# A change to a kernel

A Trainium2 kernel in Tile. Each change is traced through the code before it is run; then its result is given, and at the end why.

## The inputs

From the reference program:

~~~python
kernel_name = 'mk_decoder_preln_d4_seqx_r8_8dcc5b'
~~~

The reference program's inputs, by name, type and shape:

~~~text
x: float32 [4, 512, 128]
ctx_1024: float32 [4, 77, 128]
mask_BxS2_bk0: bool [4, 77]
L0_attn_W_attn: float32 [128, 384]
L0_attn_b_attn: float32 [384]
L0_attn_W_proj: float32 [128, 128]
L0_attn_b_proj: float32 [128]
L0_attn_temperature: float32 [1]
L0_xattn_Wk: float32 [128, 128]
L0_xattn_Wv: float32 [128, 128]
L0_xattn_bv: float32 [128]
L0_xattn_Wq: float32 [128, 128]
L0_xattn_bq: float32 [128]
L0_xattn_Wo: float32 [128, 128]
L0_xattn_bo: float32 [128]
L0_ffn_gate_w: float32 [16, 128]
L0_ffn_gate_bias: float32 [16]
L0_ffn_Wg: float32 [16, 64, 128]
L0_ffn_Wu: float32 [16, 64, 128]
L0_ffn_Wd: float32 [16, 128, 64]
L0_ffn_Ws_g: float32 [128, 128]
L0_ffn_Ws_u: float32 [128, 128]
L0_ffn_Ws_d: float32 [128, 128]
L1_attn_wq: float32 [128, 128]
L1_attn_wk: float32 [128, 128]
L1_attn_wv: float32 [128, 128]
L1_attn_wo: float32 [128, 128]
L1_attn_bo: float32 [128]
L1_xattn_w_sim: float32 [384]
L1_xattn_b_sim: float32 [1]
L1_xattn_W_qv: float32 [512, 128]
L1_xattn_b_qv: float32 [128]
L1_ffn_router_w: float32 [64, 128]
L1_ffn_e_bias: float32 [64]
L1_ffn_gate_w: float32 [64, 128, 64]
L1_ffn_up_w: float32 [64, 128, 64]
L1_ffn_down_w: float32 [64, 64, 128]
L1_ffn_sh_gate_w: float32 [128, 256]
L1_ffn_sh_up_w: float32 [128, 256]
L1_ffn_sh_down_w: float32 [256, 128]
L2_attn_W: float32 [128, 384]
L2_xattn_rms_scale: float32 [128]
L2_xattn_q_w: float32 [4, 128, 32]
L2_xattn_kv_w: float32 [2, 1, 128, 32]
L2_xattn_out_w: float32 [4, 32, 128]
L2_ffn_Wq: float32 [16, 128, 64]
L2_ffn_Wk: float32 [16, 128, 64]
L2_ffn_Wv: float32 [16, 8, 128, 64]
L2_ffn_Wo: float32 [16, 8, 64, 128]
L2_ffn_Wsel_v: float32 [16, 8, 128]
L2_ffn_Wsel_o: float32 [16, 8, 128]
L2_ffn_ln1_g: float32 [128]
L2_ffn_ln1_b: float32 [128]
L2_ffn_ln2_g: float32 [128]
L2_ffn_ln2_b: float32 [128]
L2_ffn_W1: float32 [128, 512]
L2_ffn_b1: float32 [512]
L2_ffn_W2: float32 [512, 128]
L2_ffn_b2: float32 [128]
L3_attn_Wq: float32 [128, 128]
L3_attn_Wk: float32 [128, 128]
L3_attn_Wv: float32 [128, 128]
L3_xattn_w_q: float32 [128, 1024]
L3_xattn_w_k: float32 [128, 1024]
L3_xattn_w_v: float32 [128, 1024]
L3_xattn_w_o: float32 [1024, 128]
L3_ffn_gate_w: bfloat16 [32, 128]
L3_ffn_bias: float32 [32]
L3_ffn_W1: bfloat16 [32, 128, 64]
L3_ffn_W3: bfloat16 [32, 128, 64]
L3_ffn_W2: bfloat16 [32, 64, 128]
L3_ffn_sw1: bfloat16 [64, 128]
L3_ffn_sw3: bfloat16 [64, 128]
L3_ffn_sw2: bfloat16 [128, 64]
~~~

## The kernel

This version passes the check below. Parts that the changes do not touch are left out, as marked.

~~~python
import math
from contextlib import ExitStack
import numpy as np
import concourse.bacc as bacc
import concourse.bass as bass
import concourse.tile as tile
from concourse import bass_isa, mybir
from concourse.bass_utils import run_bass_kernel_spmd
from concourse.masks import make_identity
F32 = mybir.dt.float32
BF16 = mybir.dt.bfloat16
U8 = mybir.dt.uint8
AF = mybir.ActivationFunctionType
ALU = mybir.AluOpType
AX = mybir.AxisListType
PSUM = bass.MemoryType.PSUM
P = 128
B, S, D = 4, 512, 128
NT = B * S // P
TB = S // P
L = 77
BIG = 1.0e30
PAD = -3.0e38
FILL = -2.3819763e38
UNITS = 8
class Pack:
    def __init__(self):
        self.parts, self.at, self.n = [], {}, 0
    def add(self, name, a):
        a = np.asarray(a)
        a = a.reshape(a.shape[0], -1)
        self.at[name] = (a.shape[0], self.n, a.shape[1])
        self.parts.append(a)
        self.n += a.shape[1]
    def array(self):
        out = np.zeros((P, self.n), self.parts[0].dtype)
        for (rows, at, cols), a in zip(self.at.values(), self.parts):
            out[:rows, at : at + cols] = a
        return out
def col(v):
    return np.asarray(v).reshape(-1, 1)
def row(v):
    return np.asarray(v).reshape(1, -1)
def rep(v):
    v = np.asarray(v).reshape(1, -1)
    return np.broadcast_to(v, (P, v.shape[1]))
def pairs_in(w):
    return np.asarray(w).transpose(1, 0, 2)
def pairs_out(w):
    w = np.asarray(w)
    e, i, d = w.shape
    return w.reshape(e // 2, 2 * i, d).transpose(1, 0, 2)
def expert_packs(packs, stage, wg, wu, wd, sg, su, sd):
    n, i = wd.shape[1], sg.shape[1]
    units = [(wg.reshape(P, n, P)[:, u], wu.reshape(P, n, P)[:, u], wd[:, u]) for u in range(n)]
    units += [(sg[:, c : c + P], su[:, c : c + P], sd[c : c + P]) for c in range(0, i, P)]
    parts = -(-len(units) // UNITS)
    for k in range(parts):
        p = packs[f"{stage}.{k}"] = Pack()
        for u in range(k * len(units) // parts, (k + 1) * len(units) // parts):
            for name, a in zip("gud", units[u]):
                whole = np.zeros((P, P), a.dtype)
                whole[: a.shape[0], : a.shape[1]] = a
                p.add(f"{name}{u}", whole)
def rope_tables(pos, half, timescale_exp):
    ang = pos.astype(np.float32)[None, :] / timescale_exp.astype(np.float32)[:, None]
    return np.cos(ang).astype(np.float32), np.sin(ang).astype(np.float32)
def pack_all(inp):
# ... lines 69 to 83 left out
    one, zero = np.ones((32, S), f32), np.zeros((32, S), f32)
    p.add("cos", np.tile(np.concatenate([c, c, one]), (2, 1)))
    p.add("sin", np.tile(np.concatenate([-s, s, zero]), (2, 1)))
# ... lines 87 to 107 left out
    both, pos = np.zeros((P, 4 * P), f32), np.zeros((34, S), f32)
# ... lines 109 to 157 left out
    turn = np.concatenate([np.arange(16, 32), np.arange(16)])
# ... lines 159 to 162 left out
    p.add("k", np.tile(kw, (1, 4)))
    p.add("kr", np.tile(kw[:, turn], (1, 4)))
    p.add("v", np.tile(vw, (1, 4)))
# ... lines 166 to 168 left out
    for n, pos in (("q", np.arange(L, L + S)), ("k", np.arange(L))):
# ... lines 170 to 172 left out
        p.add("cos" + n, np.tile(np.concatenate([c, c]), (4, 1)))
        p.add("sin" + n, np.tile(np.concatenate([-s, s]), (4, 1)))
# ... lines 175 to 177 left out
    for hp in range(8):
# ... lines 179 to 217 left out
    def __init__(self, t, at):
        self.t, self.at = t, at
    def __getitem__(self, name):
        rows, at, cols = self.at[name]
        return self.t[:rows, at : at + cols]
class Net:
    BUFS = 4
    def __init__(self, ctx, tc, packs, dram, stages):
# ... lines 226 to 229 left out
        self.turn = 0
        nc = self.nc
        pool = lambda name, bufs, **kw: ctx.enter_context(tc.tile_pool(name=name, bufs=bufs, **kw))
# ... lines 233 to 235 left out
        self.ps = pool("ps", 6, space=PSUM)
        self.pacc = pool("pacc", 2, space=PSUM)
        k = self.keep
        self.x = k.tile([P, NT, D], F32, name="x")
        self.xn = k.tile([P, NT, D], F32, name="xn")
        self.xT = k.tile([P, NT * P], F32, name="xT")
# ... lines 242 to 245 left out
        self.ident = k.tile([P, P], F32, name="ident")
        make_identity(nc, self.ident)
        self.ones = k.tile([P, P], F32, name="ones")
        nc.gpsimd.memset(self.ones, 1.0)
        self.identb = k.tile([P, P], BF16, name="identb")
        nc.vector.tensor_copy(self.identb, self.ident)
        self.causal = k.tile([P, P], BF16, name="causal")
# ... lines 253 to 257 left out
        self.eps = k.tile([P, 2], F32, name="eps")
        nc.gpsimd.memset(self.eps[:, 0:1], 1e-5)
        nc.gpsimd.memset(self.eps[:, 1:2], 1e-6)
    def load(self, name, pool, tag):
        at, n = self.packs[name]
        src = self.dram[name]
        t = pool.tile([P, n], F32, tag=tag, name="w_" + name.replace(".", "_"))
        cast = src.dtype != F32
        (self.nc.gpsimd if cast else self.nc.sync).dma_start(t, src)
        return Weights(t, at)
    def take(self, name):
        assert self.queue[self.taken] == name
        self.taken += 1
        while len(self.loaded) < min(self.taken + self.BUFS - 2, len(self.queue)):
            self.loaded.append(self.load(self.queue[len(self.loaded)], self.wpool, "w"))
        return self.loaded[self.taken - 1]
    def mm(self, shape=(P, 512)):
        return self.ps.tile(list(shape), F32, tag="mm", name="mm")
    def acc(self, shape=(P, 512)):
        return self.pacc.tile(list(shape), F32, tag="acc", name="acc")
    def dot(self, out, *pairs):
        for i, (lhsT, rhs) in enumerate(pairs):
            self.nc.tensor.matmul(out, lhsT=lhsT, rhs=rhs, start=i == 0, stop=i == len(pairs) - 1)
    def move(self, out, in_):
        self.turn ^= 1
        if self.turn:
            self.nc.vector.tensor_copy(out, in_)
        else:
            self.nc.scalar.copy(out, in_)
    def transpose4(self, out, ins):
        r = ins[0].shape[1]
        t = self.mm()
        for j, a in enumerate(ins):
            self.nc.tensor.transpose(t[:r, j * P : j * P + a.shape[0]], a, self.ident)
        self.move(out, t[:r, : len(ins) * P])
    def tt(self, out, a, b, op):
        self.nc.vector.tensor_tensor(out, a, b, op)
    def add_rows(self, b, ps):
        xs = self.x[:, TB * b : TB * b + TB, :]
        self.tt(xs, xs, ps, ALU.add)
    def turned(self, yT):
        t = self.mm((P, TB, P))
        for j in range(TB):
            self.nc.tensor.transpose(t[:, j, :], yT[:, j * P : j * P + P], self.ident)
        return t
    def add_columns(self, b, yT):
        self.add_rows(b, self.turned(yT))
    def rsqrt(self, out, var, eps, scale=1.0):
        n = var.shape[0]
        self.nc.scalar.activation(out, var, AF.Sqrt, bias=eps[:n], scale=scale)
        self.nc.vector.reciprocal(out, out)
    def moments(self, src, n, pool, tag):
        nc = self.nc
        rows = src(0).shape[0]
        st = pool.tile([P, n, 6], F32, tag=tag + "st", name="st")
        mv = pool.tile([P, n, 2], F32, tag=tag + "mv", name="mv")
        for t in range(n):
            nc.vector.bn_stats(st[:rows, t, :], src(t))
            nc.vector.bn_aggr(mv[:rows, t, :], st[:rows, t, :])
        return mv
    def layernorm(self):
        nc = self.nc
        mv = self.moments(lambda t: self.x[:, t, :], NT, self.small, "ln")
        rstd = self.small.tile([P, NT], F32, tag="rstd", name="rstd")
        self.rsqrt(rstd, mv[:, :, 1], self.eps[:, 0:1])
        for t in range(NT):
            nc.vector.tensor_scalar(
                self.xn[:, t, :], self.x[:, t, :], mv[:, t, 0:1], rstd[:, t : t + 1],
                ALU.subtract, ALU.mult,
            )
        for b in range(B):
            self.transpose4(self.tokens(b), [self.xn[:, TB * b + j, :] for j in range(TB)])
    def tokens(self, b):
        return self.xT[:, b * S : (b + 1) * S]
    def tile_of(self, t):
        return self.xT[:, t * P : (t + 1) * P]
    def softmax(self, ps, n, pool):
        nc = self.nc
        m = pool.tile([P, n], F32, tag="sm_m", name="sm_m")
        nc.vector.tensor_reduce(m, ps, AX.X, ALU.max)
        e = pool.tile([P, n, L], F32, tag="sm_e", name="sm_e", bufs=3)
        self.tt(e, ps, m.unsqueeze(2).to_broadcast([P, n, L]), ALU.subtract)
        nc.scalar.activation(e, e, AF.Exp)
        s = pool.tile([P, n], F32, tag="sm_s", name="sm_s")
        nc.vector.tensor_reduce(s, e, AX.X, ALU.add)
        nc.vector.reciprocal(s, s)
        self.tt(e, e, s.unsqueeze(2).to_broadcast([P, n, L]), ALU.mult)
        return e
    def top2(self, v, pool, tag):
        lead, h = list(v.shape[:-1]), v.shape[-1] // 2
        def new(name, n):
            return pool.tile(lead + [n], F32, tag=f"{tag}{name}{n}", name=name)
# ... lines 350 to 362 left out
    def allowed_groups(self, sb, E, G, TG, pool):
# ... lines 364 to 367 left out
        gs = pool.tile([P, NT, G], F32, tag="gs", name="gs")
# ... lines 369 to 371 left out
        gt = pool.tile([P, NT, G, G], F32, tag="ggt", name="ggt")
        eq = pool.tile([P, NT, G, G], F32, tag="geq", name="geq")
# ... lines 374 to 379 left out
        rank = pool.tile([P, NT, G], F32, tag="rank", name="rank")
# ... lines 381 to 384 left out
    def logits(self, w, E):
        per = 512 // E
        for t0 in range(0, NT, per):
            n = min(per, NT - t0)
            ps = self.mm((P, n, E))
            for t in range(n):
                self.dot(ps[:, t, :], (self.tile_of(t0 + t), w))
            yield t0, n, ps
    def topk_weights(self, sb, sig, E, k, pool):
        nc = self.nc
        m8 = pool.tile([P, NT, 8], F32, tag="m8", name="m8")
# ... lines 396 to 399 left out
        hit = pool.tile([P, NT, E + 8], F32, tag="hit", name="hit")
        for t in range(NT):
            nc.vector.match_replace(hit[:, t, :], m8[:, t, :], sb[:, t, :], -PAD)
        w = pool.tile([P, NT, E], F32, tag="w", name="w")
        nc.vector.tensor_scalar(w, hit[:, :, :E], -PAD, None, ALU.is_equal)
        return w
    def scaled(self, w, E, pool, floor=None, eps=0.0, scale=1.0):
        nc = self.nc
        s = pool.tile([P, NT], F32, tag="wsum", name="wsum")
        nc.vector.tensor_reduce(s, w, AX.X, ALU.add)
        if floor is not None:
            nc.vector.tensor_scalar(s, s, floor, None, ALU.max)
        else:
            nc.vector.tensor_scalar(s, s, eps, None, ALU.add)
        nc.vector.reciprocal(s, s)
        if scale != 1.0:
            nc.vector.tensor_scalar(s, s, scale, None, ALU.mult)
        self.tt(w, w, s.unsqueeze(2).to_broadcast([P, NT, E]), ALU.mult)
    def transposed_weights(self, w, E, out, pool):
        nc = self.nc
        n = out.shape[0] // 3
        rest = pool.tile([P, NT, E], F32, name="w_rest")
        w3 = pool.tile([P, NT, E // n, 3, n], BF16, name="w3")
# ... lines 423 to 427 left out
        for g in range(E // n):
            for b in range(B):
                t = self.ps.tile([3 * n, S], BF16, tag="mm", name="mm")
# ... lines 431 to 436 left out
    def selector(self, n, pool):
        nc = self.nc
        s = pool.tile([3 * n, n], F32, name="sel_f")
        self.tt(s, self.ident[: 3 * n, :n], self.ident[: 3 * n, n : 2 * n], ALU.add)
        self.tt(s, s, self.ident[: 3 * n, 2 * n : 3 * n], ALU.add)
        sel = pool.tile([3 * n, n * 64], BF16, name="sel")
        nc.gpsimd.tensor_copy(
            sel.rearrange("e (n i) -> e n i", i=64), s.unsqueeze(2).to_broadcast([3 * n, n, 64])
        )
        return sel
    def experts(self, stage, E, cwT, sel):
        nc = self.nc
        names = [n for n in self.queue if n.startswith(stage) and n[-1].isdigit()]
        with self.tc.tile_pool(name="ex", bufs=3) as pool:
            y = pool.tile([P, B, S], F32, name="y", bufs=1)
            for name in names:
                W = self.take(name)
                units = [int(k[1:]) for k in W.at if k[0] == "g"]
                for b in range(B):
                    xb = self.tokens(b)
                    acc = self.acc()
                    for u in units:
# ... lines 459 to 461 left out
                        h = pool.tile([P, S], F32, tag="h", name="h")
# ... lines 463 to 478 left out
    def l0_attn(self):
        nc, tc = self.nc, self.tc
        W = self.take("l0_attn")
        with tc.tile_pool(name="a0", bufs=2) as pool:
            one = lambda shape, name, dt=F32: pool.tile(shape, dt, name=name, bufs=1)
# ... lines 484 to 500 left out
            for b in range(B):
# ... lines 502 to 509 left out
                den = pool.tile([P, TB, 16], F32, tag="den", name="den")
                y = pool.tile([P, 4, S], F32, tag="y", name="y", bufs=1)
                for g in range(4):
                    c = slice(g * P, g * P + P)
                    q = pool.tile([P, S], F32, tag="q", name="q")
                    k = pool.tile([P, S], F32, tag="k", name="k")
# ... lines 516 to 520 left out
                    eT = [pool.tile([P, TB, S], F32, tag=f"eT{j}", name="eT", bufs=1) for j in range(4)]
                    def score(i, j):
                        r, n = slice(32 * j, 32 * j + 32), (i + 1) * P
                        s = self.mm()
                        nc.tensor.matmul(s[:, :n], lhsT=q[r, i * P : n], rhs=k[r, :n], start=True, stop=False)
                        return s
                    def turn(e, i, j):
                        t = self.mm((P, TB, P))
                        for kt in range(i + 1):
                            nc.tensor.transpose(t[:, kt, :], e[:, kt * P : kt * P + P], self.ident)
                        self.move(eT[j][:, : i + 1, i * P : i * P + P], t[:, : i + 1, :])
                    waiting = []
                    for i in range(TB):
# ... lines 534 to 542 left out
                        for w in waiting:
                            turn(*w)
                        waiting = es
                    for w in waiting:
                        turn(*w)
# ... lines 548 to 556 left out
                d3 = pool.tile([P, TB, 3, 16], BF16, tag="d3", name="d3")
# ... lines 558 to 571 left out
    def in_three(self, out, w, pool, tag):
        nc = self.nc
        r, n = w.shape[1], w.shape[2]
        rest = pool.tile([P, r, n], F32, tag=tag, name=tag)
        nc.vector.tensor_copy(out[:, :, 0, :], w)
        self.tt(rest, w, out[:, :, 0, :], ALU.subtract)
        nc.vector.tensor_copy(out[:, :, 1, :], rest)
        self.tt(out[:, :, 2, :], rest, out[:, :, 1, :], ALU.subtract)
    def turned3(self, parts, pool):
        nc = self.nc
        n = 3 * parts.shape[3]
        t = self.ps.tile([n, S], BF16, tag="mm", name="mm")
        for j in range(TB):
            nc.tensor.transpose(t[:, j * P : j * P + P], parts[:, j].rearrange("p k n -> p (k n)"), self.identb)
        out = pool.tile([n, S], BF16, tag=f"turned{n}", name="turned")
        nc.scalar.copy(out, t)
        return out
    def staggered(self, items, first, second):
        waiting = []
        for item in items:
            waiting.append((first(*item), *item))
            if len(waiting) > 2:
                second(*waiting.pop(0))
        for w in waiting:
            second(*w)
    def in_groups(self, groups, first, second):
        waiting = []
        for group in groups:
            done = [(first(*item), *item) for item in group]
            for w in waiting:
                second(*w)
            waiting = done
        for w in waiting:
            second(*w)
    def exps(self, s, den, pool, bufs=4):
        nc = self.nc
        n = s.shape[1]
        m = pool.tile([P, 1], F32, tag="at_m", name="at_m", bufs=bufs)
        nc.vector.tensor_reduce(m, s, AX.X, ALU.max, negate=True)
        e = pool.tile([P, S], F32, tag="at_e", name="at_e", bufs=bufs)
        nc.scalar.activation(e[:, :n], s, AF.Exp, bias=m, accum_out=den)
        return e[:, :n]
    def keys_first(self, e, pool):
        n = e.shape[1]
        eT = pool.tile([P, S], F32, tag="at_t", name="at_t", bufs=3)
        self.transpose4(eT[:, :n], [e[:, kt * P : kt * P + P] for kt in range(n // P)])
        return eT
    def project(self, b, yT, w, bias):
        ps = self.mm((P, TB, D))
        for j in range(TB):
            self.dot(ps[:, j, :], (yT[:, j * P : j * P + P], w), (self.ones[0:1, :], bias))
        self.add_rows(b, ps)
    def l0_xattn(self):
        nc, tc = self.nc, self.tc
        W = self.take("l0_xattn")
        scale = 1.0 / math.sqrt(D)
        with tc.tile_pool(name="x0", bufs=2) as pool:
            kT = pool.tile([P, B * L], F32, name="kT", bufs=1)
            vT = pool.tile([P, B * L], F32, name="vT", bufs=1)
# ... lines 631 to 636 left out
            vo = pool.tile([L, B, D], F32, name="vo", bufs=1)
# ... lines 638 to 641 left out
            for b in range(B):
                pq = self.mm()
                self.dot(pq, (W["Wq"], self.tokens(b)))
                q = pool.tile([P, S], F32, tag="q", name="q")
# ... lines 646 to 650 left out
                eT = pool.tile([L, S], F32, tag="eT", name="eT")
# ... lines 652 to 656 left out
    def l0_ffn(self):
        tc = self.tc
        E = 16
        W = self.take("l0_ffn.gate")
        with tc.tile_pool(name="f0", bufs=1) as pool:
            cwT = pool.tile([3 * E, 1, NT * P], BF16, name="cwT")
            sel = self.selector(E, pool)
            with tc.tile_pool(name="r0", bufs=1) as rp:
# ... lines 665 to 672 left out
    def scores(self, gate, bias, E, pool):
        nc = self.nc
        sig = pool.tile([P, NT, E], F32, tag="sig", name="sig")
        sb = pool.tile([P, NT, E + 8], F32, tag="sb", name="sb")
        nc.gpsimd.memset(sb[:, :, E:], PAD)
        for t0, n, ps in self.logits(gate, E):
            nc.scalar.activation(sig[:, t0 : t0 + n, :], ps, AF.Sigmoid)
        self.tt(sb[:, :, :E], sig, bias.unsqueeze(1).to_broadcast([P, NT, E]), ALU.add)
        return sig, sb
    def l1_attn(self):
        nc, tc = self.nc, self.tc
        W = self.take("l1_attn")
        with tc.tile_pool(name="a1", bufs=2) as pool:
            for b in range(B):
                pq = self.mm()
                self.dot(pq, (W["wq"], self.tokens(b)))
                q = pool.tile([P, S], F32, tag="q", name="q")
                self.elu1(q, pq, pool)
                kv = self.acc((P, D + 1))
                for j in range(TB):
                    xt = self.tile_of(TB * b + j)
# ... lines 694 to 696 left out
                    k = pool.tile([P, D], F32, tag="k", name="k")
                    self.elu1(k, pk[:, 0, :], pool)
                    v = pool.tile([P, D + 1], F32, tag="v", name="v")
                    nc.scalar.copy(v[:, :D], pk[:, 1, :])
                    nc.gpsimd.memset(v[:, D:], 1.0)
                    nc.tensor.matmul(kv, lhsT=k, rhs=v, start=j == 0, stop=j == TB - 1)
                m = pool.tile([P, D + 16], F32, tag="m", name="m")
                self.tt(m[:, :D], kv[:, :D], self.const["block"], ALU.mult)
                nc.vector.tensor_scalar(m[:, D:], self.const["block16"], kv[:, D : D + 1], None, ALU.mult)
                y = pool.tile([P, TB, 16, 8], F32, tag="y", name="y")
                for j0 in range(0, TB, 2):
                    po = self.mm((P, 2, D + 16))
                    for j in range(2):
                        self.dot(po[:, j, :], (q[:, (j0 + j) * P : (j0 + j + 1) * P], m))
                    den = pool.tile([P, 2, 16], F32, tag="den", name="den")
                    nc.vector.tensor_scalar(den, po[:, :, D:], 1e-6, None, ALU.add)
                    nc.vector.reciprocal(den, den)
                    for j in range(2):
                        self.tt(
                            y[:, j0 + j], po[:, j, :D].rearrange("p (h d) -> p h d", d=8),
                            den[:, j, :].unsqueeze(2).to_broadcast([P, 16, 8]), ALU.mult,
                        )
                yT = pool.tile([P, S], F32, tag="yT", name="yT")
                self.transpose4(yT, [y[:, j].rearrange("p h d -> p (h d)") for j in range(TB)])
                self.project(b, yT, W["wo"], W["bo"])
    def elu1(self, out, ps, pool):
        nc = self.nc
        n = ps.shape[1]
        e = pool.tile([P, S], F32, tag="elu", name="elu", bufs=3)
        nc.vector.tensor_scalar(e[:, :n], ps, 0.0, None, ALU.min)
        nc.scalar.activation(e[:, :n], e[:, :n], AF.Exp)
        nc.vector.scalar_tensor_tensor(out, ps, 0.0, e[:, :n], ALU.max, ALU.add)
    def l1_xattn(self):
        nc, tc = self.nc, self.tc
        W = self.take("l1_xattn")
        w = W["w"]
        W4 = [W["W"][:, i * D : (i + 1) * D] for i in range(4)]
        with tc.tile_pool(name="x1", bufs=2) as pool:
            r = pool.tile([P, B * L], F32, name="r", bufs=1)
            nc.vector.tensor_scalar(r, self.const["ctxT"], w[:, 2:3], w[:, 0:1], ALU.mult, ALU.add)
            dw = pool.tile([1, B * L], F32, name="dw", bufs=1)
# ... lines 738 to 740 left out
            for b in range(B):
                cb = slice(b * L, b * L + L)
                s = self.mm((P, TB, L))
                for j in range(TB):
                    self.dot(s[:, j, :], (self.tile_of(TB * b + j), r[:, cb]), (self.ones[0:1, :], dw[:, cb]))
                mx = pool.tile([P, TB], F32, tag="mx", name="mx")
                nc.vector.tensor_reduce(mx, s, AX.X, ALU.max)
                e = self.softmax(s, TB, pool)
                eT = pool.tile([L, S], F32, tag="eT", name="eT")
                self.transpose4(eT, [e[:, j, :] for j in range(TB)])
                ph = self.mm()
                self.dot(ph, (self.const["ctx"][:, b * D : (b + 1) * D], eT))
                hq = pool.tile([P, S], F32, tag="hq", name="hq")
                nc.scalar.copy(hq, ph)
                ehq = pool.tile([P, S], F32, tag="ehq", name="ehq")
                self.tt(ehq, self.tokens(b), hq, ALU.mult)
                m1 = pool.tile([P, 1], F32, tag="m1", name="m1")
                nc.vector.tensor_reduce(m1, mx, AX.X, ALU.max)
                mg = pool.tile([P, 1], F32, tag="mg", name="mg")
                nc.gpsimd.partition_all_reduce(mg, m1, P, bass_isa.ReduceOp.max)
                nc.vector.tensor_scalar(mx, mx, mg, None, ALU.subtract)
                nc.scalar.activation(mx, mx, AF.Exp)
                ph = self.mm((P, 2))
                self.dot(ph[:, 0:1], *[(self.xn[:, TB * b + j, :], mx[:, j : j + 1]) for j in range(TB)])
                self.dot(ph[:, 1:2], *[(self.ones, mx[:, j : j + 1]) for j in range(TB)])
                hc = pool.tile([P, 2], F32, tag="hc", name="hc")
                nc.vector.reciprocal(hc[:, 0:1], ph[:, 1:2])
                self.tt(hc[:, 1:2], hc[:, 0:1], ph[:, 0:1], ALU.mult)
                w14 = pool.tile([P, D], F32, tag="w14", name="w14")
                nc.vector.scalar_tensor_tensor(w14, W4[3], hc[:, 1:2], W4[0], ALU.mult, ALU.add)
                ps = self.mm((P, TB, D))
                for j in range(TB):
                    c = slice(j * P, j * P + P)
                    self.dot(
                        ps[:, j, :], (self.tile_of(TB * b + j), w14), (hq[:, c], W4[1]),
# ... lines 776 to 778 left out
    def l1_ffn(self):
        tc = self.tc
        E = 64
        W = self.take("l1_ffn.gate")
        with tc.tile_pool(name="f1", bufs=1) as pool:
            cwT = pool.tile([96, 2, NT * P], BF16, name="cwT")
            with tc.tile_pool(name="r1", bufs=1) as rp:
                sig, sb = self.scores(W["gate"], W["bias"], E, rp)
                self.allowed_groups(sb[:, :, :E], E, 8, 4, rp)
                w = self.topk_weights(sb, sig, E, 8, rp)
# ... lines 789 to 793 left out
    def l2_attn(self):
        nc, tc = self.nc, self.tc
        W = self.take("l2_attn")
        w = W["w"]
        with tc.tile_pool(name="a2", bufs=2) as pool:
            for b in range(B):
                xb = self.tokens(b)
                q = pool.tile([P, S], F32, tag="q", name="q")
                k = pool.tile([P, S], F32, tag="k", name="k")
                pq, pk = self.mm(), self.mm()
                self.dot(pq, (w[:, :D], xb))
                nc.scalar.mul(q, pq, 1.0 / math.sqrt(D))
                self.dot(pk, (w[:, D : 2 * D], xb))
                nc.vector.tensor_copy(k, pk)
                eT = pool.tile([P, TB, S], F32, tag="eT", name="eT")
                v = pool.tile([P, TB, D], F32, tag="v", name="v")
# ... lines 810 to 812 left out
                st = pool.tile([P, 3, TB], F32, tag="st", name="st")
                for j in range(TB):
                    s = self.mm()
                    self.dot(s, (k[:, j * P : j * P + P], q))
                    nc.vector.tensor_reduce(st[:, 0, j : j + 1], s, AX.X, ALU.max, negate=True)
                    nc.scalar.activation(
                        eT[:, j, :], s, AF.Exp, bias=st[:, 0, j : j + 1], accum_out=st[:, 1, j : j + 1]
                    )
                nc.vector.reciprocal(st[:, 2, :], st[:, 1, :])
                self.tt(v, pv, st[:, 2, :].unsqueeze(2).to_broadcast([P, TB, D]), ALU.mult)
                ps = self.acc((P, TB, D))
                for i in range(TB):
                    self.dot(ps[:, i, :], *[(eT[:, j, i * P : i * P + P], v[:, j, :]) for j in range(TB)])
                self.add_rows(b, ps)
    def l2_xattn(self):
        nc, tc = self.nc, self.tc
        W = self.take("l2_xattn")
        H = 4
        with tc.tile_pool(name="x2", bufs=2) as pool:
            one = lambda shape, name: pool.tile(shape, F32, name=name, bufs=1)
            s1 = one([P, 1], "s1")
            nc.vector.tensor_scalar(s1, W["rms"], 1.0, None, ALU.add)
            mask8 = pool.tile([P, B * L], U8, name="mask8", bufs=1)
            nc.sync.dma_start(mask8, self.dram["mask"])
            mask, fill = one([P, B, L], "mask"), one([P, B, L], "fill")
            nc.vector.tensor_copy(mask.rearrange("p b l -> p (b l)"), mask8)
            nc.vector.tensor_scalar(fill, mask, 1.0, -FILL, ALU.subtract, ALU.mult)
            def rms(src, n, name):
                rows = src(0).shape[0]
                mv = self.moments(src, n, pool, name)[:rows]
                r = one([P, n], name)[:rows]
                self.tt(r, mv[:, :, 0], mv[:, :, 0], ALU.mult)
                self.tt(r, r, mv[:, :, 1], ALU.add)
                self.rsqrt(r, r, self.eps[:, 1:2])
                return r
            ctx = self.const["ctx"].rearrange("l (b d) -> l b d", b=B)
            rc = rms(lambda b: ctx[:, b, :], B, "rc")
            cn = one([L, B, D], "cn")
            self.tt(cn, ctx, rc.unsqueeze(2).to_broadcast([L, B, D]), ALU.mult)
            pt = self.mm()
            for b in range(B):
                nc.tensor.transpose(pt[:, b * L : b * L + L], cn[:, b, :], self.ident[:L, :L])
            cT = one([P, B * L], "cT")
            nc.vector.tensor_scalar(cT, pt[:, : B * L], s1, None, ALU.mult)
# ... lines 857 to 861 left out
            view = lambda ps: ps[:, : B * L].rearrange("p (b l) -> p b l", b=B)
            wide = lambda name: W[name].unsqueeze(1).to_broadcast([P, B, L])
            self.tt(t1, view(pk), wide("cosk"), ALU.mult)
            self.tt(t2, view(pr), wide("sink"), ALU.mult)
            kb = one([P, B, H, L], "kb")
            nc.gpsimd.memset(kb, 0.0)
            for h in range(H):
                r = slice(32 * h, 32 * h + 32)
                self.tt(kb[r, :, h, :], t1[r], t2[r], ALU.add)
            vT = one([P, B * L], "vT")
            self.move(vT, pv[:, : B * L])
            vo = one([L, B, H, D], "vo")
            for b in range(B):
                for h in range(H):
                    r = slice(32 * h, 32 * h + 32)
                    po = self.mm((P, D))
                    self.dot(po[:L], (vT[r, b * L : b * L + L], W["o"][r, :]))
                    self.move(vo[:, b, h, :], po[:L])
            rx = rms(lambda t: self.xn[:, t, :], NT, "rx")
            for b in range(B):
                xr = pool.tile([P, TB, D], F32, tag="xr", name="xr")
                self.tt(
                    xr, self.xn[:, TB * b : TB * b + TB, :],
                    rx[:, TB * b : TB * b + TB].unsqueeze(2).to_broadcast([P, TB, D]), ALU.mult,
                )
                pt = self.mm((P, TB, P))
                for j in range(TB):
                    nc.tensor.transpose(pt[:, j, :], xr[:, j, :], self.ident)
                xrT = pool.tile([P, S], F32, tag="xrT", name="xrT")
                nc.vector.tensor_scalar(xrT, pt.rearrange("p j t -> p (j t)"), s1, None, ALU.mult)
                pq, pr = self.mm(), self.mm()
                self.dot(pq, (W["q"], xrT))
                self.dot(pr, (W["qr"], xrT))
                q = pool.tile([P, S], F32, tag="q", name="q")
                q2 = pool.tile([P, S], F32, tag="q2", name="q2")
                self.tt(q, pq, W["cosq"], ALU.mult)
                self.tt(q2, pr, W["sinq"], ALU.mult)
                self.tt(q, q, q2, ALU.add)
                ps = self.acc((P, TB, D))
                for j in range(TB):
                    s = self.mm((P, H, L))
                    self.dot(
                        s.rearrange("p h l -> p (h l)"),
                        (q[:, j * P : j * P + P], kb[:, b].rearrange("p h l -> p (h l)")),
                    )
                    lg = pool.tile([P, H, L], F32, tag="lg", name="lg")
                    self.tt(lg, s, mask[:, b, :].unsqueeze(1).to_broadcast([P, H, L]), ALU.mult)
                    self.tt(lg, lg, fill[:, b, :].unsqueeze(1).to_broadcast([P, H, L]), ALU.add)
                    e = self.softmax(lg, H, pool)
                    eT = pool.tile([L, H * P], F32, tag="eT", name="eT")
                    self.transpose4(eT, [e[:, h, :] for h in range(H)])
                    self.dot(ps[:, j, :], *[(eT[:, h * P : h * P + P], vo[:, b, h, :]) for h in range(H)])
                self.add_rows(b, ps)
    def l2_ffn(self):
        nc, tc = self.nc, self.tc
        H, E = 16, 8
        W = self.take("l2_ffn.gate")
        with tc.tile_pool(name="f2", bufs=1) as whole:
            gv = whole.tile([P, NT, H, E], F32, name="gv")
            go = whole.tile([P, NT, H, E], F32, name="go")
            y = whole.tile([P, B, S], F32, name="y")
            with tc.tile_pool(name="g2", bufs=1) as gp:
                for b in range(B):
                    t = slice(TB * b, TB * b + TB)
                    for gate, w in ((gv[:, t], W["v"]), (go[:, t], W["o"])):
                        ps = self.mm((P, TB, H * E))
# ... lines 928 to 932 left out
            with tc.tile_pool(name="h2", bufs=2) as pool:
                sel = self.selector3(2 * E, pool)
                for hp in range(H // 2):
                    W = self.take(f"l2_ffn.{hp}")
                    for b in range(B):
                        oT, gT = self.moe_heads(b, hp, W, gv, go, pool)
                        acc = self.acc()
                        for e in range(E):
                            c = self.mm()
                            self.dot(c, (sel[:, e].rearrange("r h i -> r (h i)"), gT))
                            h = pool.tile([P, S], F32, tag="og", name="og", bufs=3)
                            self.tt(h, oT, c, ALU.mult)
                            nc.tensor.matmul(
                                acc, lhsT=W["o"][:, e * D : e * D + D], rhs=h, start=e == 0, stop=e == E - 1
                            )
                        if hp == 0:
                            nc.scalar.copy(y[:, b, :], acc)
                        else:
                            self.tt(y[:, b, :], y[:, b, :], acc, ALU.add)
            W = self.take("l2_ffn.dense")
            with tc.tile_pool(name="d2", bufs=2) as pool:
                for b in range(B):
                    self.l2_dense(b, y[:, b, :], W, pool)
    def selector3(self, n, pool):
        nc = self.nc
        s = pool.tile([3 * n, n], F32, name="sel3f", bufs=1)
        self.tt(s, self.ident[: 3 * n, :n], self.ident[: 3 * n, n : 2 * n], ALU.add)
        self.tt(s, s, self.ident[: 3 * n, 2 * n : 3 * n], ALU.add)
        sel = pool.tile([3 * n, n // 2, 2, 64], BF16, name="sel3", bufs=1)
        nc.gpsimd.tensor_copy(
            sel, s.rearrange("r (h e) -> r e h", h=2).unsqueeze(3).to_broadcast([3 * n, n // 2, 2, 64])
        )
        return sel
    def keep_two(self, s, pool):
        nc = self.nc
        r = s.shape[1]
        _, lo = self.top2(s, pool, "k2")
        new = lambda n, name: pool.tile([P, r, n], F32, tag=name, name=name)
        gt, eq = new(8, "k_gt"), new(8, "k_eq")
        lob = lo.to_broadcast([P, r, 8])
        self.tt(gt, s, lob, ALU.is_gt)
        self.tt(eq, s, lob, ALU.is_equal)
        above = new(1, "k_n")
        nc.vector.tensor_reduce(above, gt, AX.X, ALU.add)
        a, c = eq, None
        for i, d in enumerate((1, 2, 4)):
            c = new(8, f"k_c{i % 2}")
            nc.gpsimd.tensor_copy(c[:, :, :d], a[:, :, :d])
            self.tt(c[:, :, d:], a[:, :, d:], a[:, :, : 8 - d], ALU.add)
            a = c
        self.tt(c, c, above.to_broadcast([P, r, 8]), ALU.add)
        nc.vector.scalar_tensor_tensor(c, c, 2.0, eq, ALU.is_le, ALU.mult)
        self.tt(c, c, gt, ALU.add)
        self.tt(s, s, c, ALU.mult)
    def moe_heads(self, b, hp, W, gv, go, pool):
        nc = self.nc
        xb = self.tokens(b)
        qk = {}
        for n, scale in (("q", 0.125), ("k", 1.0)):
# ... lines 992 to 994 left out
            t = pool.tile([P, S], F32, tag="r_" + n, name="r_" + n)
            t2 = pool.tile([P, S], F32, tag="r_2", name="r_2")
            nc.vector.scalar_tensor_tensor(t, p0, scale, self.const["cos"], ALU.mult, ALU.mult)
            nc.vector.scalar_tensor_tensor(t2, p1, scale, self.const["sin"], ALU.mult, ALU.mult)
            nc.gpsimd.tensor_tensor(t, t, t2, ALU.add)
            qk[n] = t
        v = pool.tile([P, TB, 2, 64], F32, tag="v", name="v")
        for hl in range(2):
            for j in range(TB):
# ... lines 1004 to 1008 left out
                t = pool.tile([P, 64, 8], F32, tag="gvx", name="gvx", bufs=3)
                g = gv[:, TB * b + j, 2 * hp + hl, :]
                self.tt(t, pv, g.unsqueeze(1).to_broadcast([P, 64, 8]), ALU.mult)
                nc.vector.tensor_reduce(v[:, j, hl, :], t, AX.X, ALU.add)
        den = pool.tile([P, TB, 2], F32, tag="den", name="den")
        po = self.acc()
        eT = [pool.tile([P, TB, S], F32, tag=f"eT{hl}", name="eT") for hl in range(2)]
        def score(i, hl):
            r = slice(64 * hl, 64 * hl + 64)
            s = self.mm()
            self.dot(s, (qk["q"][r, i * P : i * P + P], qk["k"][r, :]))
            return self.exps(s, den[:, i, hl : hl + 1], pool, bufs=6)
        def turn(e, i, hl):
            t = self.mm((P, TB, P))
            for j in range(TB):
                nc.tensor.transpose(t[:, j, :], e[:, j * P : j * P + P], self.ident)
            self.move(eT[hl][:, :, i * P : i * P + P], t)
        self.in_groups([[(i, hl) for hl in range(2)] for i in range(TB)], score, turn)
        for j in range(TB):
            for hl in range(2):
                nc.tensor.matmul(
                    po[64 * hl : 64 * hl + 64, :], lhsT=v[:, j, hl, :], rhs=eT[hl][:, j, :],
                    start=j == 0, stop=j == TB - 1,
                )
        oT = pool.tile([P, S], F32, tag="oT", name="oT")
        nc.scalar.copy(oT, po)
        nc.vector.reciprocal(den, den)
        g = pool.tile([P, TB, 2, 8], F32, tag="gd", name="gd")
        self.tt(
            g, go[:, TB * b : TB * b + TB, 2 * hp : 2 * hp + 2, :],
            den.unsqueeze(3).to_broadcast([P, TB, 2, 8]), ALU.mult,
        )
        g3 = pool.tile([P, TB, 3, 16], BF16, tag="g3", name="g3")
# ... lines 1042 to 1044 left out
    def l2_dense(self, b, yT, W, pool):
        nc = self.nc
        z = pool.tile([P, TB, D], F32, tag="d_z", name="d_z")
        self.tt(z, self.xn[:, TB * b : TB * b + TB, :], self.turned(yT), ALU.add)
        self.norm_rows(z, pool)
        pt = self.mm((P, TB, P))
        for j in range(TB):
            nc.tensor.transpose(pt[:, j, :], z[:, j, :], self.ident)
        sT = pool.tile([P, S], F32, tag="d_s", name="d_s")
        nc.vector.tensor_scalar(sT, pt.rearrange("p j t -> p (j t)"), W["g1"], W["c1"], ALU.mult, ALU.add)
        hT = pool.tile([P, 4, S], F32, tag="d_h", name="d_h")
# ... lines 1056 to 1059 left out
        py = self.mm()
        self.dot(py, *[(W["W2"][:, f * D : f * D + D], hT[:, f, :]) for f in range(4)])
        nc.vector.scalar_tensor_tensor(yT, py, W["b2"], sT, ALU.add, ALU.add)
        self.move(z, self.turned(yT))
        self.norm_rows(z, pool)
        self.tt(z, z, W["g2"].unsqueeze(1).to_broadcast([P, TB, D]), ALU.mult)
        self.tt(z, z, W["c2"].unsqueeze(1).to_broadcast([P, TB, D]), ALU.add)
        self.add_rows(b, z)
    def norm_rows(self, z, pool):
        mv = self.moments(lambda j: z[:, j, :], TB, pool, "nr")
        rstd = pool.tile([P, TB], F32, tag="nr_r", name="nr_r")
        self.rsqrt(rstd, mv[:, :, 1], self.eps[:, 0:1])
        for j in range(TB):
            self.nc.vector.tensor_scalar(
                z[:, j, :], z[:, j, :], mv[:, j, 0:1], rstd[:, j : j + 1], ALU.subtract, ALU.mult
            )
    def l3_attn(self):
        nc, tc = self.nc, self.tc
        W = self.take("l3_attn")
        with tc.tile_pool(name="a3", bufs=1) as pool, tc.tile_pool(name="a3w", bufs=2) as wp:
            q = pool.tile([P, B, S], F32, name="q")
            k = pool.tile([P, B, S], F32, name="k")
            v = pool.tile([P, B, TB, D], F32, name="v")
            pT = pool.tile([P, B, TB, S], F32, name="pT")
            for b in range(B):
                xb = self.tokens(b)
                ps = self.mm()
                self.dot(ps, (W["Wq"], xb))
                nc.scalar.mul(q[:, b, :], ps, 1.0 / math.sqrt(D))
                ps = self.mm((P, 4, D))
                for c in range(4):
                    self.dot(ps[:, c, :], (xb[:, c::4], W["Wk"]))
                self.move(k[:, b, :], ps.rearrange("p c d -> p (c d)"))
                ps = self.mm((P, TB, D))
                for j in range(TB):
                    self.dot(ps[:, j, :], (self.tile_of(TB * b + j), W["Wv"]))
                self.move(v[:, b], ps)
            for j in range(TB):
                n, at = S - j * P, j * P
                m = wp.tile([P, S], F32, tag="m", name="m")
                ss = []
                for b in range(B):
                    s = self.mm()
                    self.dot(s[:, :n], (k[:, b, at : at + P], q[:, b, at:]))
                    ss.append(s)
                    if b == 0:
                        nc.scalar.copy(m[:, :n], s[:, :n])
                    else:
                        self.tt(m[:, :n], s[:, :n], m[:, :n], ALU.max)
                for b in range(B):
                    p = pT[:, b, j, at:]
                    self.tt(p, ss[b][:, :n], m[:, :n], ALU.subtract)
                    nc.scalar.activation(p, p, AF.Exp)
                d = wp.tile([P, S], F32, tag="d", name="d")
                d2 = wp.tile([P, S], F32, tag="d2", name="d2")
                nc.gpsimd.tensor_tensor(d[:, :n], pT[:, 0, j, at:], pT[:, 1, j, at:], ALU.add)
                nc.gpsimd.tensor_tensor(d2[:, :n], pT[:, 2, j, at:], pT[:, 3, j, at:], ALU.add)
                self.tt(d[:, :n], d[:, :n], d2[:, :n], ALU.add)
                nc.vector.reciprocal(d[:, :n], d[:, :n])
                for b in range(B):
                    p = pT[:, b, j, at:]
                    self.tt(p, p, d[:, :n], ALU.mult)
                    nc.gpsimd.affine_select(
                        out=p[:, :P], in_=p[:, :P], pattern=[[1, P]], compare_op=ALU.is_ge,
                        fill=1e-9, base=0, channel_multiplier=-1,
                    )
                    if j:
                        nc.gpsimd.memset(pT[:, b, j, :at], 1e-9)
            for b in range(B):
                ps = self.acc((P, TB, D))
                for i in range(TB):
                    self.dot(ps[:, i, :], *[(pT[:, b, j, i * P : i * P + P], v[:, b, j, :]) for j in range(TB)])
                self.add_rows(b, ps)
    def l3_xattn(self):
        nc, tc = self.nc, self.tc
        HP = 8
        W = self.take("l3_xattn.kv")
        with tc.tile_pool(name="x3", bufs=2) as pool:
            kb = pool.tile([P, HP, B, 2, L], F32, name="kb", bufs=1)
            nc.gpsimd.memset(kb, 0.0)
            vT = pool.tile([P, HP, B * L], F32, name="vT", bufs=1)
            for hp in range(HP):
                c = slice(hp * P, hp * P + P)
                pk = self.mm((P, B, L))
                self.dot(pk.rearrange("p b l -> p (b l)"), (W["k"][:, c], self.const["ctxT"]))
                for h in range(2):
                    r = slice(64 * h, 64 * h + 64)
                    self.move(kb[r, hp, :, h, :], pk[r])
                pv = self.mm()
                self.dot(pv[:, : B * L], (W["v"][:, c], self.const["ctxT"]))
                self.move(vT[:, hp, :], pv[:, : B * L])
            W = self.take("l3_xattn.qo")
            for b in range(B):
                acc = self.acc()
                for hp in range(HP):
                    c = slice(hp * P, hp * P + P)
                    vo = pool.tile([L, 2, D], F32, tag="vo", name="vo")
                    for h in range(2):
                        r = slice(64 * h, 64 * h + 64)
                        po = self.mm((P, D))
                        self.dot(po[:L], (vT[r, hp, b * L : b * L + L], W["o"][r, c]))
                        self.move(vo[:, h, :], po[:L])
                    pq = self.mm()
                    self.dot(pq, (W["q"][:, c], self.tokens(b)))
                    q = pool.tile([P, S], F32, tag="q", name="q")
                    nc.scalar.mul(q, pq, 0.125)
                    es = []
                    for j0 in range(0, TB, 2):
                        s = self.mm((P, 4, L))
                        for j in range(2):
                            self.dot(
                                s[:, 2 * j : 2 * j + 2, :].rearrange("p h l -> p (h l)"),
                                (q[:, (j0 + j) * P : (j0 + j + 1) * P], kb[:, hp, b].rearrange("p h l -> p (h l)")),
                            )
                        es.append(self.softmax(s, 4, pool))
                    for h in range(2):
                        eT = pool.tile([L, S], F32, tag="eT", name="eT", bufs=3)
                        self.transpose4(eT, [es[j // 2][:, 2 * (j % 2) + h, :] for j in range(TB)])
                        nc.tensor.matmul(
                            acc, lhsT=vo[:, h, :], rhs=eT,
                            start=hp == 0 and h == 0, stop=hp == HP - 1 and h == 1,
                        )
                yT = pool.tile([P, S], F32, tag="yT", name="yT")
                nc.scalar.copy(yT, acc)
                self.add_columns(b, yT)
    def l3_ffn(self):
        nc, tc = self.nc, self.tc
        E, C = 32, 2 * 512 * 4 // 32
        bias, W = self.take("l3_ffn.bias"), self.take("l3_ffn.gate")
        with tc.tile_pool(name="f3", bufs=1) as pool:
            cwT = pool.tile([3 * E, 1, NT * P], BF16, name="cwT")
            sel = self.selector(E, pool)
            with tc.tile_pool(name="r3", bufs=1) as rp:
                sig, sb = self.scores(W["gate"], bias["bias"], E, rp)
                hit = self.topk_weights(sb, sig, E, 4, rp)
                w = rp.tile([P, NT, E], F32, name="wf")
                self.tt(w, hit, sig, ALU.mult)
                self.scaled(w, E, rp, floor=1e-12)
                before = rp.tile([P, NT, E], F32, name="before")
                nc.vector.memset(before[:, 0, :], 0.0)
                for t in range(1, NT):
                    self.tt(before[:, t, :], before[:, t - 1, :], hit[:, t - 1, :], ALU.add)
                pp = self.mm((P, NT, E))
                for t in range(NT):
                    self.dot(pp[:, t, :], (self.const["upper"], hit[:, t, :]), (self.ones, before[:, t, :]))
                fits = rp.tile([P, NT, E], F32, name="fits")
                nc.vector.tensor_scalar(fits, pp, float(C), None, ALU.is_lt)
                self.tt(w, w, fits, ALU.mult)
                self.transposed_weights(w, E, cwT, rp)
            self.experts("l3_ffn", E, cwT, sel)
STAGES = (
    "l0_attn", "l0_xattn", "l0_ffn", "l1_attn", "l1_xattn", "l1_ffn",
    "l2_attn", "l2_xattn", "l2_ffn", "l3_attn", "l3_xattn", "l3_ffn",
)
def build(nc, packs, dram, out):
    with tile.TileContext(nc) as tc, ExitStack() as ctx:
        net = Net(ctx, tc, packs, dram, STAGES)
        for stage in STAGES:
            net.layernorm()
            getattr(net, stage)()
        view = out.rearrange("(t p) d -> p t d", p=P)
        for b in range(B):
            t = slice(TB * b, TB * b + TB)
            nc.sync.dma_start(view[:, t, :], net.x[:, t, :])
def kernel(**inputs):
    inp = {k: np.asarray(v) for k, v in inputs.items()}
    packs = pack_all(inp)
    arrays = {n: p.array() for n, p in packs.items()}
    arrays["x"] = np.ascontiguousarray(inp["x"].reshape(B * S, D))
    arrays["mask"] = np.ascontiguousarray(
# ... lines 1230 to 1232 left out
    dram = {
        n: nc.dram_tensor(f"in_{n}".replace(".", "_"), a.shape, mybir.dt.from_np(a.dtype), kind="ExternalInput").ap()
        for n, a in arrays.items()
    }
    out = nc.dram_tensor("out", (B * S, D), F32, kind="ExternalOutput").ap()
    build(nc, {n: (p.at, p.n) for n, p in packs.items()}, dram, out)
    r = run_bass_kernel_spmd(nc, [{f"in_{n}".replace(".", "_"): a for n, a in arrays.items()}], core_ids=[0])
    return r.results[0]["out"].reshape(B, S, D)
~~~

## The check

Each version is built for the chip and then run in the instruction-level simulator with its race detector on. The run must end, and the outputs must be finite and agree with the reference within bounds. A version can fail by a data race, a semaphore race, a deadlock, NaN or inf, wrong values, a read of memory that it has not written, or a refusal by the build. The simulator fills memory that was never written with NaN and refuses most reads of bytes that still belong to an earlier tile. Tile gives a tile its slot at its first write; tiles of one tag take their slots in the order in which the code first writes them, while other ready work may be reordered; a deadlock over slots is found when the kernel is built.

## Change 1, to the kernel above

~~~diff
--- before.py
+++ after.py
@@ -1149,39 +1149,74 @@
                 self.dot(pv[:, : B * L], (W["v"][:, c], self.const["ctxT"]))
                 self.move(vT[:, hp, :], pv[:, : B * L])
             W = self.take("l3_xattn.qo")
-            for b in range(B):
-                acc = self.acc()
-                for hp in range(HP):
-                    c = slice(hp * P, hp * P + P)
-                    vo = pool.tile([L, 2, D], F32, tag="vo", name="vo")
-                    for h in range(2):
-                        r = slice(64 * h, 64 * h + 64)
-                        po = self.mm((P, D))
-                        self.dot(po[:L], (vT[r, hp, b * L : b * L + L], W["o"][r, c]))
-                        self.move(vo[:, h, :], po[:L])
-                    pq = self.mm()
-                    self.dot(pq, (W["q"][:, c], self.tokens(b)))
-                    q = pool.tile([P, S], F32, tag="q", name="q")
-                    nc.scalar.mul(q, pq, 0.125)
-                    es = []
-                    for j0 in range(0, TB, 2):
-                        s = self.mm((P, 4, L))
-                        for j in range(2):
-                            self.dot(
-                                s[:, 2 * j : 2 * j + 2, :].rearrange("p h l -> p (h l)"),
-                                (q[:, (j0 + j) * P : (j0 + j + 1) * P], kb[:, hp, b].rearrange("p h l -> p (h l)")),
-                            )
-                        es.append(self.softmax(s, 4, pool))
-                    for h in range(2):
-                        eT = pool.tile([L, S], F32, tag="eT", name="eT", bufs=3)
-                        self.transpose4(eT, [es[j // 2][:, 2 * (j % 2) + h, :] for j in range(TB)])
-                        nc.tensor.matmul(
-                            acc, lhsT=vo[:, h, :], rhs=eT,
-                            start=hp == 0 and h == 0, stop=hp == HP - 1 and h == 1,
+            items = [(b, hp) for b in range(B) for hp in range(HP)]
+            made = {}
+            accs = {}
+            def projections(b, hp):
+                c = slice(hp * P, hp * P + P)
+                pq = self.mm()
+                self.dot(pq, (W["q"][:, c], self.tokens(b)))
+                q = pool.tile([P, S], F32, tag="q", name="q")
+                nc.scalar.mul(q, pq, 0.125)
+                po = self.mm((P, 2, D))
+                for h in range(2):
+                    r = slice(64 * h, 64 * h + 64)
+                    self.dot(po[:L, h, :], (vT[r, hp, b * L : b * L + L], W["o"][r, c]))
+                vo = pool.tile([L, 2, D], F32, tag="vo", name="vo", bufs=5)
+                nc.scalar.copy(vo, po[:L])
+                made[b, hp, "q"], made[b, hp, "vo"] = q, vo
+            def scores(b, hp):
+                q = made.pop((b, hp, "q"))
+                es = []
+                for j0 in range(0, TB, 2):
+                    s = self.mm((P, 4, L))
+                    for j in range(2):
+                        self.dot(
+                            s[:, 2 * j : 2 * j + 2, :].rearrange("p h l -> p (h l)"),
+                            (q[:, (j0 + j) * P : (j0 + j + 1) * P], kb[:, hp, b].rearrange("p h l -> p (h l)")),
                         )
-                yT = pool.tile([P, S], F32, tag="yT", name="yT")
-                nc.scalar.copy(yT, acc)
-                self.add_columns(b, yT)
+                    es.append(s)
+                made[b, hp, "e"] = [self.softmax_p(s, 4, pool) for s in es]
+            def turn(b, hp):
+                es = made.pop((b, hp, "e"))
+                for h in range(2):
+                    t = self.mm((P, TB, P))
+                    for j in range(TB):
+                        nc.tensor.transpose(t[:L, j, :], es[j // 2][:, 2 * (j % 2) + h, :], self.ident)
+                    eT = pool.tile([L, S], F32, tag="eT", name="eT", bufs=4)
+                    nc.scalar.copy(eT, t[:L].rearrange("l j q -> l (j q)"))
+                    made[b, hp, h] = eT
+            def values(b, hp):
+                if hp == 0:
+                    accs[b] = self.acc()
+                vo = made.pop((b, hp, "vo"))
+                for h in range(2):
+                    nc.tensor.matmul(
+                        accs[b], lhsT=vo[:, h, :], rhs=made.pop((b, hp, h)),
+                        start=hp == 0 and h == 0, stop=hp == HP - 1 and h == 1,
+                    )
+                if hp == HP - 1:
+                    yT = pool.tile([P, S], F32, tag="yT", name="yT")
+                    nc.scalar.copy(yT, accs[b])
+                    self.add_columns(b, yT)
+            self.lagged(items, (projections, 0), (scores, 1), (values, 4), (turn, 3))
+    def lagged(self, items, *phases):
+        for r in range(len(items) + max(lag for _, lag in phases)):
+            for phase, lag in phases:
+                if 0 <= r - lag < len(items):
+                    phase(*items[r - lag])
+    def softmax_p(self, ps, n, pool):
+        nc = self.nc
+        m = pool.tile([P, n], F32, tag="sm_m", name="sm_m", bufs=4)
+        nc.vector.tensor_reduce(m, ps, AX.X, ALU.max)
+        e = pool.tile([P, n, L], F32, tag="sm_e", name="sm_e", bufs=8)
+        self.tt(e, ps, m.unsqueeze(2).to_broadcast([P, n, L]), ALU.subtract)
+        nc.scalar.activation(e, e, AF.Exp)
+        s = pool.tile([P, n], F32, tag="sm_s", name="sm_s", bufs=4)
+        nc.vector.tensor_reduce(s, e, AX.X, ALU.add)
+        nc.vector.reciprocal(s, s)
+        nc.gpsimd.tensor_tensor(e, e, s.unsqueeze(2).to_broadcast([P, n, L]), ALU.mult)
+        return e
     def l3_ffn(self):
         nc, tc = self.nc, self.tc
         E, C = 32, 2 * 512 * 4 // 32
~~~

### Trace

1. The diff, hunk by hunk.
- The `b`/`hp` loop of `l3_xattn` becomes four closures over `items`, 32 pairs `(b, hp)`.
- `projections`: `pq` (tag `mm`) and `q` (tag `q`, bufs 2). One PSUM tile `po = self.mm((P, 2, D))` replaces two `(P, D)` tiles. `vo` gets bufs 5 and one `nc.scalar.copy(vo, po[:L])`.
- `scores`: two `mm` tiles `(P, 4, L)`, then `softmax_p` on each.
- `turn`: one `mm` tile `(P, TB, P)` per head, four transposes into `t[:L, j, :]`, a scalar copy to `eT` (bufs 4).
- `values`: `accs[b]` (tag `acc`, 2 slots), two matmuls, and at `hp == 7` the `yT` copy and `add_columns`.
- `lagged`: round r runs projections(r), scores(r-1), values(r-4), turn(r-3).
- `softmax_p`: `sm_m` and `sm_s` bufs 4, `sm_e` bufs 8, final multiply moved to GpSimd.

2. The PSUM tile `po` in `projections`. Item 0, hp 0, `c = 0:128`:
- h = 0: `r = 0:64`; `lhsT = vT[0:64, 0, 0:77]`, `rhs = W["o"][0:64, 0:128]`, output `po[:77, 0, :]`, bytes 0 to 511 of each partition.
- h = 1: `r = 64:128`; `lhsT = vT[64:128, 0, 0:77]`, `rhs = W["o"][64:128, 0:128]`, output `po[:77, 1, :]`, bytes 512 to 1023.

The tile holds 2 × 128 × 4 = 1024 bytes per partition, so both halves lie in one 2 KiB bank. Both outputs cover partitions 0 to 76, quadrants 0, 1 and 2.

The Trainium skill, page "TensorE: Matmul & The Clock Gate", states that a matmul's row tile comes from the partition where `lhsT` and `rhs` start, and that matmuls in distinct row groups run concurrently, starting a few nanoseconds apart. The h = 0 matmul sits at row 0 and the h = 1 matmul at row 64, each with K = 64. They are different row tiles.

3. Does anything order the two writes into that bank? The calls are adjacent on TensorE:
`for h in range(2): ... self.dot(po[:L, h, :], ...)`.
No instruction of another engine lies between them. The column ranges are disjoint, so h = 1 does not overwrite or read what h = 0 wrote, and no data dependency links them. The only reader, `nc.scalar.copy(vo, po[:L])`, follows both. Tile gives two TensorE instructions on one bank queue order only.

The Trainium skill, page "PSUM — Partial Sum Buffer", states that different row tiles may not access the same PSUM bank at once and that software must synchronise them. It records the collision error for two row tiles writing one bank and quadrant at four or more fp32 columns per matmul, and disjoint columns do not make two accesses to a bank independent. Each matmul here writes 128 columns. In-order start and completion does not prevent overlap.

In the old code `po = self.mm((P, D))` stood inside the `h` loop, so each row tile had its own tile, and two live tiles never share a bank. A slot was reused only after `self.move(vo[:, h, :], po[:L])` had read it, which put a cross-engine wait before the next write. The change removes that separation. The unordered pair recurs in item 13 (b 1, hp 5, columns 77:154 of `vT`) and in item 31 (b 3, hp 7). This is a PSUM bank conflict, first met in round 0.

4. Written-bits in `po`. Each `dot` has one pair, so both matmuls carry `start=True`. The second clears the bank's bits but not the data of the first half, and nothing accumulates afterwards. The copy reads `po[:77]`, both halves, all written. The values alone would be right.

5. The dictionary across rounds. Rounds run 0 to 35. scores(i) runs in round i+1 and pops `q` made in round i. turn(i) runs in round i+3 and pops `e` made in round i+1. values(i) runs in round i+4 and pops `vo` from round i and `eT` from round i+3. In round 35 only values(31) passes the guard. Every pop finds its key.

6. SBUF slots: can a first write need a release that lies later in its engine's order?
- `q`, 2 slots: round r writes q(r) before scores(r-1) reads q(r-1). q(r-2) was read in round r-1. Two live tiles, two slots.
- `vo`, 5 slots: round r writes vo(r) before values(r-4) reads vo(r-4). Live: r-4 to r, five tiles. vo(5) in round 5 takes the slot of vo(0), read in round 4. It fits exactly.
- `sm_e`, 8 slots: round r writes two tiles for item r-1 while items r-2 and r-3 still hold two each. Six live of eight.
- `eT`, 4 slots: values(r-4) reads its two before turn(r-3) writes two more; at most four are held.
- `sm_m`, `sm_s`: read within their own `softmax_p` call.
- `yT`, 2 slots, one tile per batch.

No cycle over these tags.

7. PSUM slots. Tag `mm` has 6. A full round takes `pq`, `po`, two `s`, two `t`, and in rounds 11, 19, 27 and 35 one more in `turned`. Every such tile is read within the phase that writes it, at most two being open together in `scores`, so each release precedes the reuse in program order. `accs[0]` opens in round 4 and is copied in round 11; `accs[1]` opens in round 12. Two slots suffice. Its group has `start` at hp 0, h 0 and `stop` at hp 7, h 1, in a bank of its own, and both operands start at partition 0.

8. `turn`. The input `es[j // 2][:, 2 * (j % 2) + h, :]` is 128 × 77 and its transpose fills `t[:77, j, :]`, 77 × 128. All four start at partition 0, one row tile, filling 2048 bytes. For j = 3, h = 1 the index is `es[1][:, 3, :]`, which `scores` wrote for `j0 + j = 3`, head 1. The copy reads the 77 written partitions only.

9. `softmax_p`. The GpSimd multiply takes `e` and `s`, both SBUF tiles from `pool`, so no PSUM operand reaches it. The PSUM tile `ps` is read by VectorE alone, as the single PSUM input. Tile orders the ScalarE exp and VectorE reduce before the GpSimd write, and that write before the transposes. The score matmuls use all 128 partitions.

10. Space. `sm_e` grows by 5 × 1232 bytes, `vo` by 3 × 1024, `eT` by 2048: about 11 KiB per partition. The pools `keep` and `wpool` are created in lines left out of `__init__`, so the total cannot be formed.

11. Weighing. Slots, indices, operands and accumulation flags close in steps 4 to 9. A refusal for space remains possible but is not shown by the printed lines. The shared bank of `po`, written by row tiles 0 and 64 with queue order alone, is present on every item from the first. The forecast is a failure by a PSUM bank conflict at the second `self.dot(po[:L, h, :], ...)` of item (0, 0).

Verdict before the run: it fails with a data race (chance of passing: 10 in 100).

### Result

The version failed with a data race.

~~~text
PsumBankConflict: PSUM bank conflict (core 0): PE WRITE(mm_16968) and the earlier PE WRITE(mm_16968) both use PSUM bank 1, partitions 0-31, and nothing orders them: the earlier instruction is PE instruction #6876 and engine PE is only synchronized with PE instructions through #6870. PSUM collision: two Tensor Engine matmuls from different row tiles (stationary operands at SBUF partitions 0 and 64, tiling mode 64x128) write the same PSUM bank quadrant (partitions 0-76 and 0-76) without ordering. The PE array runs different row tiles of one tiling mode concurrently; on trn2 this is NRT error 1004 (PSUM_COLLISION) at 4 or more fp32 columns per matmul and silently wrong sums at 1-2 columns.
Prior Instruction I-16969 :  PE Matmult wait:S[DVE_49]>=3796 out=[dt.float32@mm_16968_set:[[256, 77], [1, 128]]] in=[dt.float32@w_l3_xattn_qo_16491_set+1024:[[2048, 64], [1, 128]], dt.float32@vT_16905_set:[[2464, 64], [1, 77]]] start_tensor_calc=True stop_tensor_calc=True tile_size=(64, 128) tile_position=(0, 0) 
Current Instruction I-16970 :  PE Matmult out=[dt.float32@mm_16968_set+128:[[256, 77], [1, 128]]] in=[dt.float32@w_l3_xattn_qo_16491_set+132096:[[2048, 64], [1, 128]], dt.float32@vT_16905_set+157696:[[2464, 64], [1, 77]]] start_tensor_calc=True stop_tensor_calc=True tile_size=(64, 128) tile_position=(64, 0)  update:S[PE_49]+=2
~~~

## Trying a fix

Steps 2 and 3 found this fault. `mm_16968` is `po` of `projections`; instructions I-16969 and I-16970 are its h = 0 and h = 1 matmuls at tile positions (0, 0) and (64, 0), both writing bank 1. A repair has to supply one PSUM tile per row tile, as the old loop did.

~~~diff
--- before.py
+++ after.py
@@ -1159,10 +1159,10 @@
                 q = pool.tile([P, S], F32, tag="q", name="q")
                 nc.scalar.mul(q, pq, 0.125)
-                po = self.mm((P, 2, D))
+                vo = pool.tile([L, 2, D], F32, tag="vo", name="vo", bufs=5)
                 for h in range(2):
                     r = slice(64 * h, 64 * h + 64)
-                    self.dot(po[:L, h, :], (vT[r, hp, b * L : b * L + L], W["o"][r, c]))
-                vo = pool.tile([L, 2, D], F32, tag="vo", name="vo", bufs=5)
-                nc.scalar.copy(vo, po[:L])
+                    po = self.mm((P, D))
+                    self.dot(po[:L], (vT[r, hp, b * L : b * L + L], W["o"][r, c]))
+                    nc.scalar.copy(vo[:, h, :], po[:L])
                 made[b, hp, "q"], made[b, hp, "vo"] = q, vo
             def scores(b, hp):
~~~

Each head's matmul now fills its own `mm` tile, and two live tiles never share a bank; a reused slot waits for the `nc.scalar.copy` that reads it. A round takes seven `mm` tiles instead of six, but each is read within its own phase, so the six slots still turn over without a cycle. SBUF is unchanged, and the failing version was built and ran. A later fault in the pipelined rounds could still be hidden, though steps 5 to 9 show none. Chance of passing: 92 in 100.

The patched version passed the check.

The run confirms the cause and the forecast; on a chip the patched version was not run. The patch cures the fault: each row tile writes its own `mm` tile. It gives up the merged `po` and the single copy into `vo`; the lagged phases stay. The forecast's "A round takes seven `mm` tiles instead of six" holds for full rounds without `turned`; rounds 11, 19 and 27 take eight instead of seven. The try's sentence "A repair has to supply one PSUM tile per row tile" is too strict: a wait that holds the second matmul until the first has completed would also order the two writes into the shared bank. The printed lines show no other place to mend.

## Why change 1 failed

The deciding rule comes from the Trainium skill, page "PSUM — Partial Sum Buffer": different row tiles must not write one bank at once, and software must synchronise them. Before the change, `po = self.mm((P, D))` inside the `h` loop gave each row tile its own bank.

A chip would be harmed too (not run): that page records error 1004 at four or more fp32 columns, and these matmuls write 128.

The trace in hindsight. Steps 2 and 3 decided it, and they hold. The counts hold on recount: rounds 0 to 35, five live `vo` tiles, six live `sm_e` tiles, and 6160 + 3072 + 2048 = 11280 bytes of growth over the three tags that step 10 lists. It left out `sm_m` and `sm_s`, which go from 2 to 4 slots of 16 bytes each, 64 bytes more before padding.

Step 10 rested on left-out pool lines and gave no total; the results settle it, since the build accepted the space and found no slot deadlock (steps 6 and 7). The patched version passed as well, with one more `mm` tile per call of `projections`. In step 7, the `turned` tile of round 35 is not on top of a full round: only values(31) runs there.

The message prints no item index, but its operand offsets confirm item (0, 0): `vT` is read at element 0 and at 157696 = 64 × 2464, so `hp * 308 + b * 77` is 0.

Step 4's claim about the values of the shared `po` stays untested, as the first run stopped at the conflict and the patched version no longer shares the tile. The trace named no second fault, and the pass of the patched version shows none in the check.

To carry over. When a change merges several matmul outputs into one PSUM tile, compare the start partitions of each matmul's `lhsT` and `rhs`: outputs from different row tiles of one tiling mode that share a PSUM bank quadrant conflict, even where their columns are disjoint, unless a wait or an explicit drain orders one write after the completion of the other. Queue order on TensorE is not such a wait.
